# A change to a kernel

A Trainium2 kernel in raw Bass for eight cores. Each change is traced through the code before it is run; then its result is given, and at the end why.

## The inputs

From the reference program:

~~~python
kernel_name = 'mk_prb_d1_jaxref_4096_1995b4'
~~~

The reference program's inputs, by name, type and shape, before any split over the cores:

~~~text
L0_attn_x: float32 [1, 8192, 4096]
L0_attn_Wq: float32 [4096, 4096]
L0_attn_bq: float32 [4096]
L0_attn_Wk: float32 [4096, 4096]
L0_attn_bk: float32 [4096]
L0_attn_Wv: float32 [4096, 4096]
L0_attn_bv: float32 [4096]
L0_attn_bias_weight: float32 [16, 3]
L0_ffn_weight: float32 [4096, 4096]
~~~

## The kernel

This version passes the check below. Parts that the changes do not touch are left out, as marked.

~~~python
import contextlib
import math
import numpy as np
import ml_dtypes
import concourse.bass as bass
import concourse.mybir as mybir
F32 = mybir.dt.float32
BF16 = mybir.dt.bfloat16
A = mybir.AluOpType
AX = mybir.AxisListType.X
ACT = mybir.ActivationFunctionType
BF = ml_dtypes.bfloat16
L = 8192
DM = 4096
FS = 512
HD = 256
NM = 16
KCH = 32
NG = 8
NS = 16
MCN = 64
EPS = 1e-5
MAGIC = 12582912.0
KB = 1024
LA = 2
WSLOT = 12
TM = 3
def _build_tables():
# ... lines 29 to 32 left out
    C = np.zeros((n, n, n), dtype=np.float32)
# ... lines 34 to 49 left out
def host_constants():
    C, rev, met = _build_tables()
    biv = C[:, :, [4, 5, 6]]
    scale = 1.0 / math.sqrt(HD)
    bivf = np.ascontiguousarray(biv.transpose(2, 0, 1).reshape(3, 64)).astype(np.float32)
    rconst = np.tile(np.repeat(rev, 8)[None, :], (2, 1)).astype(np.float32)
    dconst = np.tile((scale * np.diag(rev * met)).reshape(1, 64), (2, 1)).astype(np.float32)
    return dict(bivf=bivf, rconst=rconst, dconst=dconst)
def build():
    nc = bass.Bass("TRN2", target_bir_lowering=False)
    d_x = nc.dram_tensor("x", [L, DM], F32, kind="ExternalInput").ap()
    d_xf = nc.dram_tensor("xf", [32, 4, 128, 2048], F32, kind="ExternalInput").ap()
    d_id = nc.dram_tensor("ident", [128, 128], BF16, kind="ExternalInput").ap()
    d_xsl = nc.dram_tensor("xsl", [L, FS], F32, kind="ExternalInput").ap()
    d_wq = nc.dram_tensor("wq", [NG, 128, 4, 512], F32, kind="ExternalInput").ap()
    d_wk = nc.dram_tensor("wk", [NG, 128, 4, FS], F32, kind="ExternalInput").ap()
    d_wv = nc.dram_tensor("wv", [NG, 128, 4, FS], F32, kind="ExternalInput").ap()
    d_wf = nc.dram_tensor("wf", [DM, DM], F32, kind="ExternalInput").ap()
    d_wfs = nc.dram_tensor("wfs", [NG, 128, 4, FS], F32, kind="ExternalInput").ap()
    d_bq = nc.dram_tensor("bq", [128, 4], F32, kind="ExternalInput").ap()
    d_bk = nc.dram_tensor("bk", [128, 4], F32, kind="ExternalInput").ap()
    d_bv = nc.dram_tensor("bv", [1, FS], F32, kind="ExternalInput").ap()
    d_bwT = nc.dram_tensor("bwT", [3, 2], F32, kind="ExternalInput").ap()
    d_bivf = nc.dram_tensor("bivf", [3, 64], F32, kind="ExternalInput").ap()
    d_rc = nc.dram_tensor("rconst", [2, 64], F32, kind="ExternalInput").ap()
    d_dc = nc.dram_tensor("dconst", [2, 64], F32, kind="ExternalInput").ap()
    d_out = nc.dram_tensor("out", [L, FS], F32, kind="ExternalOutput").ap()
    d_kscr = nc.dram_tensor("k_scr", [FS, L], BF16, kind="Internal").ap()
    d_qscr = nc.dram_tensor("q_scr", [FS, L], BF16, kind="Internal").ap()
    d_vscr = nc.dram_tensor("v_scr", [L, FS], BF16, kind="Internal").ap()
    d_rows = nc.dram_tensor("rows_scr", [3, L], F32, kind="Internal").ap()
    d_y0 = nc.dram_tensor("y0_scr", [L, HD], F32, kind="Internal").ap()
    ARENA_PP = 207 * KB + 512
    arena = nc.sbuf_tensor("arena", [128, ARENA_PP], mybir.dt.uint8).__enter__()
    base = nc.lookup_mloc(arena).addr
    def at(name, shape, dtype, off):
        end = off + int(np.prod(shape[1:])) * mybir.dt.size(dtype)
        assert end <= ARENA_PP, (name, end)
        return nc.alloc_sbuf_tensor_at(name, shape, dtype, offset=base + off)
    RA, RB, RC, RD, RE, RF = (0, 32 * KB, 64 * KB + 256, 96 * KB + 256, 128 * KB + 256, 160 * KB + 256)
    RG = RF + 32 * KB
# ... lines 91 to 94 left out
    V_res = at("Vres", [128, MCN, HD + 2], BF16, RB)
    wiT = at("wiT", [128, KCH, FS], BF16, RC)
    xn = [at(f"xn{i}", [128, KCH, 512], BF16, (RD, RE)[i]) for i in range(2)]
    wsum = [at(f"wsum{i}", [128, 16, 256], BF16, RD + 8 * KB * i) for i in range(3)]
    xa = [at(f"xa{i}", [128, 16, 128], BF16, RD + 24 * KB + 4 * KB * i) for i in range(10)]
    wqb = [at(f"wqb{i}", [128, 4, 512], BF16, RE + 4 * KB * i) for i in range(8)]
    wkl = [at(f"wkl{i}", [128, 2048], F32, (RE if i < 4 else RB - 32 * KB) + 8 * KB * i) for i in range(8)]
    ring = [at(f"ring{i}", [128, 2048], F32, RF + 8 * KB * i) for i in range(4)]
# ... lines 103 to 111 left out
    expS = [at(f"expS{i}", [128, 512], BF16, RF + 24 * KB + KB * i) for i in range(4)]
    q2 = [at(f"q2{i}", [128, 2, 512], BF16, RF + 28 * KB + 2 * KB * i) for i in range(2)]
    accs = at("accs", [128, 4, HD + 1], F32, RG + 4 * KB)
    xs = [at(f"xs{i}", [128, HD], F32, RE + 28 * KB + KB * i) for i in range(4)]
    yt = [at(f"yt{i}", [128, FS], F32, RF + 16 * KB + 2 * KB * i) for i in range(4)]
    _pk = [RG + 8 * KB + 256]
    def sb(n, s, d):
        off = _pk[0]
        t = at(n, s, d, off)
        _pk[0] = off + ((int(np.prod(s[1:])) * mybir.dt.size(d) + 31) // 32) * 32
        return t
# ... lines 123 to 129 left out
    tmpa = sb("tmpa", [128, 4], F32)
    tmpb = sb("tmpb", [128, 4], F32)
    tmpr = sb("tmpr", [128, 4], F32)
    nsx = sb("nsx", [128, 64], F32)
    assert _pk[0] <= RG + 12 * KB
    _pk[0] = RG + 12 * KB
    stat = sb("stat", [128, NM, 4, 4], F32)
    sx_all = sb("sx_all", [128, 64], F32)
# ... lines 138 to 161 left out
    pb = [es.enter_context(nc.psum_tensor(f"pb{i}", [128, 512], F32)) for i in range(8)]
# ... lines 163 to 165 left out
    def sem(name):
        return es.enter_context(nc.semaphore(name))
# ... lines 168 to 194 left out
    s_sr, s_ex, s_pv, s_ac, s_ae = sem("SCORE"), sem("EXP"), sem("PV"), sem("ACCDONE"), sem("ACCEV")
    s_l2 = [sem(f"L2LD{i}") for i in range(3)]
    s_t2 = sem("TILE2")
    s_xit = [sem(f"XITOK{h}") for h in range(2)]
    s_xs2 = sem("XISUMS")
    s_xs = [sem(f"XSLD{i}") for i in range(4)]
    s_xb, s_nrm = sem("XSBIAS"), sem("NORMALISED")
    s_yst = [sem(f"Y0ST{i}") for i in range(4)]
# ... lines 203 to 206 left out
    s_yb, s_y = sem("YBIAS"), sem("YFFN")
    s_ff = sem("FFNMM")
# ... lines 209 to 213 left out
    def units_of(m):
        if m < 4:
            return range(16 + 5 * (m - 2), 21 + 5 * (m - 2))
        return range(26 + 4 * (m - 4), min(30 + 4 * (m - 4), 4 * NM))
# ... lines 218 to 229 left out
    def ring_free(t):
        if t[0] == "tm":
            u = 4 * t[1] + t[2] // 2
            if t[1] >= TM:
                return (s_rg, ranged(u)) if early_range(t[1], t[2] // 2) else (s_bs, 2 * u + t[2] % 2 + 1)
            return (s_xnt[1], u + 1) if t[2] % 2 else (s_tg, 8 * u + 8)
        if t[0] == "fm":
            return s_xc, 8 * (t[1] - TM) + t[2] + 1
        if t[0] == "wq":
            return s_wqc, t[2] + 1
        return s_wvc, t[2] + 1
    def landed(t):
        if t[0] == "tm" and t[1] == 0 and t[2] >= 4:
            return s_tf[t[2] - 4], 16
        if t[0] in ("wq", "wv"):
            return (s_wql if t[0] == "wq" else s_wvl)[t[2]], 16
        n = pos[t]
        return s_ld[n % 4], 16 * (n // 4 + 1 - (3 if t[1] else 0))
    def tm_tile(m, g):
        if m == 0 and g >= 4:
            return first[g - 4], firstb[g - 4]
        n = pos["tm", m, g]
        return ring[n % 4], ringb[n % 4]
    def wq_tile(g):
        return first[g - 4] if g >= 4 else ring[pos["wq", 0, g] % 4]
    def early_range(m, lc):
        return m >= 7 and lc < 2
    def ranged(u):
        return sum(early_range(v // 4, v % 4) for v in range(u + 1))
    tiles2, nwf = [], 0
    for s in range(NS):
        per = [("tm", s, g) for g in range(8) if not early_range(s, g // 2)]
# ... lines 262 to 265 left out
        if s == WSLOT:
            per += [("wi", 0, g) for g in range(8)]
        if s > WSLOT:
            per += [("xi", 0, g) for g in range(4) if g // 2 == s - WSLOT - 1]
        tiles2.append(per)
    assert nwf == 64
    flat2 = [t for per in tiles2 for t in per]
    pos2 = {t: n for n, t in enumerate(flat2)}
    others = [t for t in flat2 if t[0] != "xi"]
    def ring2_free(t):
        if t[0] == "xi":
            return s_xit[1], 8 * t[1] + t[2] + 1
        return s_t2, others.index(t) + 1
    flat3 = [("xi", lt, g) for lt in range(NS) for g in range(8) if lt or g >= 4]
    pos3 = {t: n for n, t in enumerate(flat3)}
    products = dict(M1=("S1", "T1", ((0, 0, 1), (1, 1, 1))), M2=("S2", "B11", ((1, 0, 1), (1, 1, -1))),
                    M3=("A11", "T3", ((0, 1, 1), (1, 1, 1))), M4=("A22", "T4", ((0, 0, 1), (1, 0, 1))),
                    M5=("S5", "B22", ((0, 0, -1), (0, 1, 1))), M6=("S6", "T6", ((1, 1, 1),)),
                    M7=("S7", "T7", ((0, 0, 1),)))
    groups = ((("M5", "M1"), ("M2", "M7"), ("M3", "M4"), ("M6",)),
              (("M2", "M6"), ("M5", "M1"), ("M7", "M3"), ("M4",)))
    place = (dict(A11=0, A22=1, A12=2, S7=2, A21=3, S6=3, S5=4, S1=5, S2=6),
             dict(A11=7, A22=8, A12=9, S7=9, A21=4, S6=4, S5=5, S1=6, S2=2))
    ffn_at = {0: 0, 16: 1, 22: 2, 28: 3, 34: 4, 40: 5, 46: 6, 52: 7}
    def left(p, name):
        return xa[place[p][name]]
    def right(name):
        if name in ("T1", "T6", "T7"):
            return wsum[("T1", "T6", "T7").index(name)]
        a, b = dict(B11=(0, 0), T3=(0, 1), T4=(1, 0), B22=(1, 1))[name]
        return wiT[:, 16 * a:16 * a + 16, 256 * b:256 * b + 256]
    def norm_bank(m, j):
        return 7 if m == 1 else 6 + j % 2
    def tr_bank(m, t):
        return t_bank[m][t % len(t_bank[m])]
    def pv_done(i):
        s, mc = divmod(i, MCN)
        return (s_ac, 4 * (s + 1)) if mc == MCN - 1 else (s_pv, 63 * s + mc + 1)
    def xi_part(g):
        return g if g < 4 else (2, 3, 0, 1)[g - 4]
    def tile_src(t):
        kind, m, g = t
        if kind == "fm":
            return d_xf[2 * m + g % 2, g // 2]
        if kind == "xi":
            return d_xf[2 * m + g // 4, xi_part(g)]
        if kind == "tm":
            r = (4 * m + g // 2) * 128
            return d_x[r:r + 128, (g % 2) * 2048:(g % 2 + 1) * 2048]
        if kind == "wf":
            return d_wf[(g // 2) * 128:(g // 2 + 1) * 128, (g % 2) * 2048:(g % 2 + 1) * 2048]
        return {"wk": d_wk, "wv": d_wv, "wq": d_wq, "wi": d_wfs}[kind][g].rearrange("p a b -> p (a b)")
    def chunks(t, width):
        return t[:].rearrange("p (a b) -> p a b", b=width)
    def load(e, t):
        n = pos[t]
        if n >= 4:
            e.wait_ge(*ring_free(tiles[n - 4]))
        e.dma_start(out=ring[n % 4][:], in_=tile_src(t)).then_inc(landed(t)[0], 16)
    def sync_prog(e):
# ... lines 326 to 337 left out
        def k_chunk(h, c):
            e.dma_start(out=K_res[:, :, c * 1024:(c + 1) * 1024],
                        in_=d_kscr[h * HD:(h + 1) * HD, c * 1024:(c + 1) * 1024].rearrange(
                            "(a p) t -> p a t", p=128)).then_inc(s_kc[c], 16)
        def v_chunk(h, c):
            e.dma_start(out=V_res[:, 8 * c:8 * c + 8, 0:HD],
                        in_=d_vscr[c * 1024:(c + 1) * 1024, h * HD:(h + 1) * HD].rearrange(
                            "(a p) f -> p a f", p=128)).then_inc(s_vc[c], 16)
        def q_load(s):
            h, lt = divmod(s, NS)
            e.dma_start(out=q2[s % 2][:], in_=d_qscr[h * HD:(h + 1) * HD, lt * 512:(lt + 1) * 512].rearrange(
                "(a p) t -> p a t", p=128)).then_inc(s_q2[s % 2], 16)
# ... lines 350 to 366 left out
        for s in range(NS):
# ... lines 368 to 370 left out
            for k, t in enumerate(tiles2[s]):
                n = pos2[t]
                if n >= 3:
                    e.wait_ge(*ring2_free(flat2[n - 3]))
                e.dma_start(out=ring[n % 3][:], in_=tile_src(t)).then_inc(s_l2[n % 3], 16)
                if k == 1:
                    for lc in range(4):
                        r = s * 512 + lc * 128
                        if s >= 1:
                            e.wait_ge(s_yst[lc], 16 * s)
                        else:
                            e.wait_ge(s_pg, 12 * NM)
                        e.dma_start(out=xs[lc][:], in_=d_xsl[r:r + 128, 0:HD]).then_inc(s_xs[lc], 16)
        for c in range(8):
            i = 15 * MCN + 8 * c + 7
# ... lines 386 to 389 left out
        def y_load(lt, lc):
            r = lt * 512 + lc * 128
            if lt:
                e.wait_ge(s_out[lc], 16 * lt)
            e.wait_ge(s_yst[lc], 16 * (lt + 1))
            e.dma_start(out=yt[lc][:, 0:HD], in_=d_y0[r:r + 128, :]).then_inc(s_yl[lc], 16)
            e.dma_start(out=yt[lc][:, HD:FS], in_=d_xsl[r:r + 128, HD:FS]).then_inc(s_yl[lc], 16)
        def load3(t):
            n = pos3[t]
            if n >= 2:
                e.wait_ge(*ring2_free(flat3[n - 2]))
            e.dma_start(out=ring[n % 2][:], in_=tile_src(t)).then_inc(s_l3[n % 2], 16)
        e.wait_ge(s_t2, len(others))
        e.wait_ge(s_xit[1], 4)
        for s in range(NS, 2 * NS):
            lt = s - NS
            e.wait_ge(s_sr, MCN * s)
            if s + 1 < 2 * NS:
                q_load(s + 1)
            todo = [("xi", lt, g) for g in range(4, 8)] + [("xi", lt + 1, g) for g in range(4) if lt + 1 < NS]
            load3(todo[0])
            load3(todo[1])
            for lc in range(4):
                y_load(lt, lc)
            for t in todo[2:]:
                load3(t)
        for lc in range(4):
            e.wait_ge(s_out[lc], 16 * NS)
    def vector_prog(e):
        nv = [0]
        def then_self(inst):
            nv[0] += 1
            inst.then_inc(s_vself, 1)
        def wait_self():
            e.wait_ge(s_vself, nv[0])
# ... lines 425 to 427 left out
        def bilinear():
            e.wait_ge(s_cst, 16 * 7)
            e.wait_ge(s_amm, 1)
            then_self(e.tensor_mul(out=c_A[:], in0=pb[7][0:2, 0:64], in1=c_rc[:]))
            wait_self()
            then_self(e.tensor_add(out=c_A[:], in0=c_A[:], in1=c_dc[:]))
            then_self(e.tensor_copy(out=bqTb[:], in_=bqT[:]))
            wait_self()
            e.tensor_copy(out=c_Abf[:], in_=c_A[:]).then_inc(s_abf, 1)
        def range_half(src, g, last):
            then_self(e.reduce_max(out=mx2[:, g % 2, g // 2:g // 2 + 1], in_=src, axis=AX))
            e.tensor_reduce(out=mn2[:, g % 2, g // 2:g // 2 + 1], in_=src, axis=AX, op=A.min).then_inc(last, 1)
        def moments(m, lc):
# ... lines 441 to 443 left out
            for h in range(2):
                e.wait_ge(*landed(("tm", m, 2 * lc + h)))
                src = tm_tile(m, 2 * lc + h)[0]
                for i in range(4):
# ... lines 448 to 451 left out
                    else:
                        inst.then_inc(s_bs, 1)
            wait_self()
            e.wait_ge(s_bs, 2 * u + 2)
# ... lines 456 to 458 left out
        def means(m, lc):
            u = 4 * m + lc
            e.wait_ge(s_mv, u + 1)
            e.tensor_copy(out=stat[:, m, 1, lc:lc + 1], in_=st_mv[:, u % 8, 0:1]).then_inc(s_mean, 1)
        def rstds(m, lc):
            u = 4 * m + lc
            e.wait_ge(s_sd, u + 1)
            e.reciprocal(out=stat[:, m, 0, lc:lc + 1], in_=st_sd[:, u % 8:u % 8 + 1]).then_inc(s_rs, 1)
# ... lines 467 to 497 left out
        def norm_sum(m, j):
            e.wait_ge(s_sq, 8 * m + 2 * j + 2)
            if 4 * m + j >= 2:
                e.wait_ge(s_nm, 4 * m + j - 1)
            e.tensor_tensor(out=sqs[j % 2][:], in0=sq[0][:], in1=sq[1][:], op=A.add).then_inc(s_sqs, 1)
        def norm_max(m, j):
            e.wait_ge(s_nm, 4 * m + j + 1)
            e.reduce_max(out=nmx[:, j, m:m + 1], in_=pb[norm_bank(m, j)][:], axis=AX).then_inc(s_nr, 1)
        def centre(m, g):
            t = ring[pos["fm", m, g] % 4]
            p, part = g % 2, g // 2
            e.wait_ge(*landed(("fm", m, g)))
            if g == 0:
                e.wait_ge(s_bcm, 16 * (m - TM + 1))
                e.wait_ge(s_pg, 12 * (m - 1))
            e.tensor_tensor(out=xn[m % 2][:, 8 * part:8 * part + 8, 256 * p:256 * p + 256],
                            in0=chunks(t, 256), in1=bc[:, 1:2, 256 * p:256 * p + 256].broadcast_to([128, 8, 256]),
                            op=A.subtract).then_inc(s_xc, 1)
        def scale(m, r):
            n = 12 * m + r
            if r == 0:
                e.wait_ge(s_bcr, 16 * (m - TM + 1))
            e.wait_ge(s_pg, n + 1)
            e.tensor_tensor(out=pb[n % 6][:], in0=pb[n % 6][:], in1=bc[:, 0, :], op=A.mult).then_inc(s_sc, 1)
        def unit_stats(u):
            moments(u // 4, u % 4)
            means(u // 4, u % 4)
            spread(u // 4, u % 4)
        for lc in range(4):
# ... lines 527 to 529 left out
        def wq_cast(g):
            e.wait_ge(*landed(("wq", 0, g)))
            if g == 0:
                e.wait_ge(s_wkc, 8)
            e.tensor_copy(out=wqb[g][:], in_=chunks(wq_tile(g), 512)).then_inc(s_wqc, 1)
        def fold_evict(k):
            e.wait_ge(s_fold, k + 1)
            e.tensor_copy(out=wqT[:, k, :], in_=pb[f_bank[k % 4]][:]).then_inc(s_fev[1], 1)
# ... lines 538 to 552 left out
        for lc in range(4):
# ... lines 554 to 569 left out
        for lc in range(4):
# ... lines 571 to 595 left out
        then_self(e.reduce_max(out=nqk[:, 0:1], in_=nmx[:, 0:2, :].rearrange("p a b -> p (a b)"), axis=AX))
        e.reduce_max(out=nqk[:, 1:2], in_=nmx[:, 2:4, :].rearrange("p a b -> p (a b)"), axis=AX).then_inc(s_nq, 1)
        e.wait_ge(s_nsq, 1)
        then_self(e.tensor_mul(out=eb[:], in0=nsr[:, 0:1], in1=nsr[:, 1:2]))
# ... lines 600 to 602 left out
        def normalise(s):
            h, lt = divmod(s, NS)
            for lc in range(4):
                e.wait_ge(s_ae, 4 * s + lc + 1)
                then_self(e.reciprocal(out=rec[:, lc:lc + 1], in_=accs[:, lc, HD:HD + 1]))
            for lc in range(4):
                dst = xs[lc][:] if h == 0 else yt[lc][:, HD:FS]
                if lc == 0:
                    wait_self()
                e.wait_ge(*((s_xb, 4 * lt + lc + 1) if h == 0 else (s_y, 8 * (lt + 1))))
                e.scalar_tensor_tensor(out=dst, in0=accs[:, lc, 0:HD], scalar=rec[:, lc:lc + 1], in1=dst,
                                       op0=A.mult, op1=A.add).then_inc(s_nrm, 1)
        def stats2_end(s):
            wait_self()
            mean, rstd = stat[:, s, 1, :], stat[:, s, 0, :]
            hi, lo = stat[:, s, 2, :], stat[:, s, 3, :]
            cols = slice(4 * s, 4 * s + 4)
            late = slice(2, 4) if early_range(s, 0) else slice(0, 4)
            then_self(e.tensor_max(out=hi[:, late], in0=mx2[:, 0, late], in1=mx2[:, 1, late]))
            then_self(e.tensor_tensor(out=lo[:, late], in0=mn2[:, 0, late], in1=mn2[:, 1, late], op=A.min))
            wait_self()
            then_self(e.tensor_sub(out=tmpa[:], in0=hi, in1=mean))
            then_self(e.tensor_sub(out=tmpb[:], in0=mean, in1=lo))
            wait_self()
            then_self(e.tensor_max(out=tmpa[:], in0=tmpa[:], in1=tmpb[:]))
            wait_self()
            then_self(e.tensor_mul(out=tmpa[:], in0=tmpa[:], in1=rstd))
            wait_self()
            then_self(e.tensor_scalar(out=sx_all[:, cols], in0=tmpa[:], scalar1=1.0 / 127.0, scalar2=1e-8,
                                      op0=A.mult, op1=A.max))
            wait_self()
            then_self(e.reciprocal(out=tmpr[:], in_=sx_all[:, cols]))
            wait_self()
            e.tensor_mul(out=rmul[:, cols], in0=tmpr[:], in1=rstd).then_inc(s_rm, 1)
        def weight_mean():
            e.wait_ge(*ring2_free(("wf", 0, 63)))
            e.reduce_sum(out=wft[:], in_=wfp[:], axis=AX).then_inc(s_wfs, 1)
        def weight_scale():
            e.wait_ge(s_wfm, 1)
            then_self(e.tensor_scalar_mul(out=s_wcol[:], in0=pb[7][:, 0:1], scalar1=1.0 / (DM * DM)))
            wait_self()
            then_self(e.tensor_scalar_add(out=r_wcol[:], in0=s_wcol[:], scalar1=1e-8))
            wait_self()
            then_self(e.reciprocal(out=r_wcol[:], in_=r_wcol[:]))
            wait_self()
        def wi_group(t, g):
            then_self(e.tensor_scalar(out=t, in0=t, scalar1=r_wcol[:], scalar2=1.0,
                                      op0=A.mult, op1=A.min))
            wait_self()
            then_self(e.tensor_scalar(out=t, in0=t, scalar1=-1.0, scalar2=MAGIC, op0=A.max, op1=A.add))
            wait_self()
            e.tensor_scalar(out=wiT[:, 4 * g:4 * g + 4, :], in0=t, scalar1=MAGIC, scalar2=None,
                            op0=A.subtract).then_inc(s_t2, 1)
        def wi_sums():
            e.wait_ge(*ring2_free(("wi", 0, 7)))
            b11, b12, b21, b22 = right("B11"), right("T3"), right("T4"), right("B22")
            then_self(e.tensor_tensor(out=right("T1")[:], in0=b11, in1=b22, op=A.add))
            then_self(e.tensor_tensor(out=right("T6")[:], in0=b11, in1=b12, op=A.add))
            then_self(e.tensor_tensor(out=right("T7")[:], in0=b21, in1=b22, op=A.add))
            wait_self()
            then_self(e.tensor_tensor(out=b12, in0=b12, in1=b22, op=A.subtract))
            then_self(e.tensor_tensor(out=b21, in0=b21, in1=b11, op=A.subtract))
            wait_self()
        def xi_sums(lt, p):
            for q in range(2):
                e.wait_ge(s_xit[q], 8 * lt + 4 * p + 4)
            a11, a12, a21, a22 = (left(p, n) for n in ("A11", "A12", "A21", "A22"))
            done = 8 * lt + 1 if p else 8 * (lt - 1) + 5
            if p or lt:
                e.wait_ge(s_ff, done)
            then_self(e.tensor_tensor(out=left(p, "S5")[:], in0=a11[:], in1=a12[:], op=A.add))
            if p or lt:
                e.wait_ge(s_ff, done + 1)
            then_self(e.tensor_tensor(out=left(p, "S1")[:], in0=a11[:], in1=a22[:], op=A.add))
            then_self(e.tensor_tensor(out=left(p, "S2")[:], in0=a21[:], in1=a22[:], op=A.add))
            wait_self()
            then_self(e.tensor_tensor(out=a12[:], in0=a12[:], in1=a22[:], op=A.subtract))
            then_self(e.tensor_tensor(out=a21[:], in0=a21[:], in1=a11[:], op=A.subtract))
            wait_self()
            e.engine_nop().then_inc(s_xs2, 1)
        def xi_tile(t, lt, g):
            p, part = g // 4, xi_part(g)
            h = part // 2
            e.wait_ge(s_bc2, 16 * (lt + 1))
            x_ = chunks(t, 256)
            cols = slice(256 * p, 256 * p + 256)
            then_self(e.tensor_tensor(out=x_, in0=x_, in1=bc[:, 0:1, cols].broadcast_to([128, 8, 256]), op=A.subtract))
            wait_self()
            then_self(e.tensor_tensor(out=x_, in0=x_, in1=bc[:, 1:2, cols].broadcast_to([128, 8, 256]), op=A.mult))
            wait_self()
            if p == 0 and lt:
                e.wait_ge(s_ff, 8 * (lt - 1) + (5 if h else 4))
            elif p == 1:
                if lt or h == 0:
                    e.wait_ge(s_ff, 8 * lt if h else 8 * lt + 1)
                if lt == 0 and h:
                    for c in range(4):
                        e.wait_ge(s_yst[c], 16 * NS)
            for q in range(2):
                buf = left(p, "A" + "12"[q] + "12"[h])
                e.tensor_scalar(out=buf[:, 8 * (part % 2):8 * (part % 2) + 8, :], in0=x_[:, :, 128 * q:128 * q + 128],
                                scalar1=MAGIC, scalar2=MAGIC, op0=A.add, op1=A.subtract).then_inc(s_xit[q], 1)
        for s in range(NS):
            if s == WSLOT:
                weight_scale()
            for k, t in enumerate(tiles2[s]):
# ... lines 709 to 722 left out
                if t == ("tm", s, 7):
                    e.wait_ge(*ring2_free(t))
                    stats2_end(s)
                if t == ("wf", 0, 63):
                    weight_mean()
                if t == ("wi", 0, 7):
                    wi_sums()
            if s == NS - 1:
                xi_sums(0, 0)
        wait_self()
        then_self(e.tensor_scalar_mul(out=sx_all[:], in0=sx_all[:], scalar1=s_wcol[:]))
        wait_self()
        then_self(e.tensor_scalar_mul(out=nsx[:], in0=sx_all[:], scalar1=-1.0))
        wait_self()
        def xi_next(lt, g):
            n = pos3["xi", lt, g]
            e.wait_ge(s_l3[n % 2], 16 * (n // 2 + 1))
            xi_tile(ring[n % 2], lt, g)
        def ffn_out(lt, i):
            n = 8 * lt + i
            p = i // 4
            e.wait_ge(s_ff, n + 1)
            e.wait_ge(s_yb, 4 * lt + 2 * p + 2)
            if n:
                e.wait_ge(s_y, n)
            parts = [(c, t) for c, name in enumerate(groups[p][i % 4]) for t in products[name][2]]
            for c, (tok, half, sign) in parts:
                lc = 2 * p + tok
                dst = yt[lc][:, half * HD:(half + 1) * HD]
                col = 4 * lt + lc
                wait_self()
                inst = e.scalar_tensor_tensor(out=dst, in0=pb[7][:, c * HD:(c + 1) * HD],
                                              scalar=(sx_all if sign > 0 else nsx)[:, col:col + 1], in1=dst,
                                              op0=A.mult, op1=A.add)
                if (c, (tok, half, sign)) == parts[-1]:
                    inst.then_inc(s_y, 1)
                else:
                    then_self(inst)
        for lt in range(NS):
            normalise(NS + lt - 1)
            for p in range(2):
                nxt = (lt, 1) if p == 0 else (lt + 1, 0)
                more = nxt[0] < NS
                for i in range(4):
                    if more and i < 2:
                        xi_next(nxt[0], 4 * nxt[1] + 2 * i)
                        xi_next(nxt[0], 4 * nxt[1] + 2 * i + 1)
                    if more and i == 2:
                        xi_sums(*nxt)
                    ffn_out(lt, 4 * p + i)
        normalise(2 * NS - 1)
    def scalar_prog(e):
        def std(m, lc):
            u = 4 * m + lc
            e.wait_ge(s_mv, u + 1)
            if u >= 8:
                e.wait_ge(s_rs, u - 7)
            e.activation(out=st_sd[:, u % 8:u % 8 + 1], in_=st_mv[:, u % 8, 1:2], func=ACT.Sqrt, bias=c_eps[:]).then_inc(s_sd, 1)
        def evict(m, r):
# ... lines 782 to 808 left out
            else:
                dst = d_vscr[m * 512 + (r - 8) * 128:m * 512 + (r - 7) * 128, :]
            e.dma_start(out=dst, in_=ob[sl][:]).then_inc(s_ob[sl], 16)
        def wk_cast(g):
            e.wait_ge(s_wkl[g], 16)
            if g == 7:
                e.wait_ge(s_tdma, 16 * 32)
            e.copy(out=wkT[:, 4 * g:4 * g + 4, :], in_=chunks(wkl[g], 512)).then_inc(s_wkc, 1)
        def tr_evict(m, lc):
            for q in range(8):
                t = 8 * (4 * m + lc) + q
                e.wait_ge(s_tg, t + 1)
                e.copy(out=xn[m % 2][:, 4 * q:4 * q + 4, lc * 128:(lc + 1) * 128],
                       in_=pb[tr_bank(m, t)][:].rearrange("p (a b) -> p a b", b=128)).then_inc(s_te, 1)
        for lc in range(4):
            std(0, lc)
# ... lines 825 to 829 left out
        e.wait_ge(s_bqm, 1)
        e.copy(out=bqe[:], in_=pb[7][:, 0:4]).then_inc(s_bqe, 1)
        for k in range(0, 32, 2):
            e.wait_ge(s_fold, k + 1)
# ... lines 834 to 845 left out
        for lc in range(4):
# ... lines 847 to 852 left out
        for lc in range(4):
# ... lines 854 to 869 left out
        def acc_evict(s):
            for lc in range(4):
                e.wait_ge(s_ac, 4 * s + lc + 1)
                if s:
                    e.wait_ge(s_nrm, 4 * (s - 1) + lc + 1)
                else:
                    e.wait_ge(s_ob[lc], 16 * 48)
                e.copy(out=accs[:, lc, :], in_=pb[lc][:, 0:HD + 1]).then_inc(s_ae, 1)
# ... lines 878 to 886 left out
    def tensor_prog(e):
        e.wait_ge(s_cst, 16 * 7)
        e.matmul(pb[7][0:2, 0:64], c_bwT[:], c_bivf[:], start=True, stop=True).then_inc(s_amm, 1)
        def bias_mm():
            e.wait_ge(s_tdma, 16 * 32)
            e.wait_ge(s_abf, 1)
            for j in range(4):
                inst = e.matmul(pb[7][:, j:j + 1], c_T[:, (j // 2) * 128:(j // 2 + 1) * 128], bqTb[:, j:j + 1],
                                start=True, stop=True)
            inst.then_inc(s_bqm, 1)
        def bank_free(n):
            if n >= 6:
                e.wait_ge(s_ev, n - 5)
                k = n - 6
                m, r = divmod(k, 12)
                if r < 8:
                    e.wait_ge(s_sq, 8 * m + r + 1)
        def proj_group(m, r, w, k):
            n = 12 * m + r
            c = r % 4
            cols = slice(c * 128, (c + 1) * 128)
            x_ = xn[m % 2]
            if r < 8:
                lhs, rhs = w[:, k, cols], x_[:, k, :]
            else:
                lhs, rhs = x_[:, k, cols], w[:, k, :]
            return e.matmul(pb[n % 6][:], lhs, rhs, start=(k == 0), stop=(k == KCH - 1))
        def streamed(m, r0, w, ready):
            for r in range(r0, r0 + 4):
                bank_free(12 * m + r)
            for g in range(8):
                ready(g)
                for k in range(4 * g, 4 * g + 4):
                    for r in range(r0, r0 + 4):
                        inst = proj_group(m, r, w, k)
                        if k == KCH - 1:
                            inst.then_inc(s_pg, 1)
# ... lines 924 to 941 left out
        def transpose_unit(m, lc):
            for q in range(8):
                transpose_group(m, 8 * (4 * m + lc) + q)
        def by_group(m, r, w):
            bank_free(12 * m + r)
            for k in range(KCH):
                if m == 1 and r % 2 == 0 and k % 4 == 0:
                    transpose_group(2, 8 * (8 + r // 2 - 2) + k // 4)
                if m >= TM and r == 0 and k % 8 == 0:
                    e.wait_ge(s_xc, 8 * (m - TM) + 2 * (k // 8) + 2)
                inst = proj_group(m, r, w, k)
            inst.then_inc(s_pg, 1)
        def norm_mm(m, j):
            q = 4 * m + j
            e.wait_ge(s_sqs, q + 1)
            if q >= 2:
                e.wait_ge(s_nr, q - 1)
            if m == 1:
                e.wait_ge(s_nr, q)
            if q == 8:
                e.wait_ge(s_te, 96)
            e.matmul(pb[norm_bank(m, j)][:], ones_b[:], sqs[j % 2][:], start=True, stop=True).then_inc(s_nm, 1)
# ... lines 964 to 983 left out
        def tokens_ready(m):
            e.wait_ge(s_te, 32 * (m + 1))
# ... lines 986 to 1000 left out
        def k_ready0(g):
            e.wait_ge(s_wkc, g + 1)
        def q_ready0(g):
            if g + 2 < 8:
                fold(g + 2)
            for i in range(2):
                e.wait_ge(s_fev[i], 2 * (g + 1))
        def v_ready0(g):
            e.wait_ge(s_wvc, g + 1)
            if g >= 6:
                norm_mm(0, g - 4)
# ... lines 1012 to 1034 left out
        def qk(i):
            s, mc = divmod(i, MCN)
            if mc == 0:
                e.wait_ge(s_q2[s % 2], 16 * (s // 2 + 1))
            if s in (0, NS) and mc % 8 == 0:
                e.wait_ge(s_kc[mc // 8], 16 * (s // NS + 1))
            if i == 0:
                e.wait_ge(s_nr, 4 * NM)
            if i == 1:
                e.wait_ge(s_ev, 12 * NM)
            if i >= 3:
                e.wait_ge(s_ex, i - 2)
            for d in range(2):
                inst = e.matmul(pb[s_bank[i % 3]][:], K_res[:, d, mc * 128:(mc + 1) * 128], q2[s % 2][:, d, :],
                                start=(d == 0), stop=(d == 1))
            inst.then_inc(s_sr, 1)
        def pv(i):
            s, mc = divmod(i, MCN)
            e.wait_ge(s_ex, i + 1)
            if i == 0:
                e.wait_ge(s_one, 1)
            if s in (0, NS) and mc % 8 == 0:
                e.wait_ge(s_vc[mc // 8], 16 * (s // NS + 1))
            for lc in range(4):
                if mc == 0 and s:
                    e.wait_ge(s_ae, 4 * (s - 1) + lc + 1)
                inst = e.matmul(pb[lc][:, 0:HD + 1], expS[i % 4][:, lc * 128:(lc + 1) * 128], V_res[:, mc, 0:HD + 1],
                                start=(mc == 0), stop=(mc == MCN - 1))
                if mc == MCN - 1:
                    inst.then_inc(s_ac, 1)
            if mc < MCN - 1:
                inst.then_inc(s_pv, 1)
        def ffn(lt, i):
            n = 8 * lt + i
            p = i // 4
            if n == 0:
                e.wait_ge(*ring2_free(("wi", 0, 7)))
            if i % 4 == 0:
                e.wait_ge(s_xs2, 2 * lt + p + 1)
            if n:
                e.wait_ge(s_y, n)
            names = groups[p][i % 4]
            for c, name in enumerate(names):
                fa, fb = left(p, products[name][0]), right(products[name][1])
                for k in range(16):
                    inst = e.matmul(pb[7][:, c * HD:(c + 1) * HD], fa[:, k, :], fb[:, k, :],
                                    start=(c == 0 and k == 0), stop=(c == len(names) - 1 and k == 15))
            inst.then_inc(s_ff, 1)
        NI = 2 * NS * MCN
        for i in range(LA):
            qk(i)
        for i in range(NI):
            s, mc = divmod(i, MCN)
            if i == WSLOT * MCN:
                e.wait_ge(s_wfs, 1)
                e.matmul(pb[7][:, 0:1], ones_f[:], wft[:], start=True, stop=True).then_inc(s_wfm, 1)
            if s >= NS and mc in ffn_at:
                ffn(s - NS, ffn_at[mc])
            if i + LA < NI:
                qk(i + LA)
            pv(i)
    def gpsimd_prog(e):
        for dst, src in ((c_bwT, d_bwT), (c_bivf, d_bivf), (c_rc, d_rc), (c_dc, d_dc), (bkT, d_bk), (bqT, d_bq),
                         (c_id, d_id)):
            e.dma_start(out=dst[:], in_=src).then_inc(s_cst, 16)
        e.wait_ge(*landed(("tm", 0, 5)))
        for g in range(8):
# ... lines 1102 to 1109 left out
        rows = d_rows.rearrange("k (m c p) -> k m p c", c=4, p=128)
        def row_store(k, m, ready, done):
            e.wait_ge(ready, 4 * m + 4)
            e.dma_start(out=rows[k, m], in_=stat[:, m, k, :], allow_slow_non_contiguous=True).then_inc(done, 16)
        def row_load(k, m, done, landed_at, there):
            e.wait_ge(done, landed_at)
            e.dma_start(out=bc[:, k, :], in_=d_rows[k, m * 512:(m + 1) * 512].rearrange(
                "(a b) -> a b", a=1).partition_broadcast(128)).then_inc(there, 16)
# ... lines 1118 to 1133 left out
        e.wait_ge(s_pg, 12 * 15 + 8)
        e.memset(V_res[:, :, HD:HD + 2], 1.0).then_inc(s_one, 1)
        e.wait_ge(s_nr, 4 * NM)
        e.dma_start(out=bv_bc[:], in_=d_bv[0:1, :].partition_broadcast(128)).then_inc(s_bvl, 16)
        e.wait_ge(s_bvl, 16)
        def y0_store(s):
            for lc in range(4):
                r = s * 512 + lc * 128
                e.wait_ge(s_nrm, 4 * s + lc + 1)
                e.dma_start(out=d_y0[r:r + 128, :], in_=xs[lc][:]).then_inc(s_yst[lc], 16)
        def ffn_rows(lt):
            e.wait_ge(s_rowm, 16 * NM)
            e.wait_ge(s_rowf, 16 * (NS if lt else 1))
            if lt:
                e.wait_ge(s_xit[1], 8 * lt)
            e.dma_start(out=bc[:], in_=d_rows[1:3, lt * 512:(lt + 1) * 512].partition_broadcast(128)
                        ).then_inc(s_bc2, 16)
        for s in range(NS):
            if s:
                y0_store(s - 1)
            for lc in range(4):
                e.wait_ge(s_xs[lc], 16 * (s + 1))
                e.tensor_tensor(out=xs[lc][:], in0=xs[lc][:], in1=bv_bc[:, 0:HD], op=A.add).then_inc(s_xb, 1)
            e.wait_ge(s_rm, s + 1)
            e.dma_start(out=rows[2, s], in_=rmul[:, 4 * s:4 * s + 4],
# ... lines 1159 to 1161 left out
        def out_store(lt, lc):
            n = 4 * lt + lc
            r = lt * 512 + lc * 128
            e.wait_ge(s_nrm, 64 + n + 1)
            e.dma_start(out=d_out[r:r + 128, :], in_=yt[lc][:]).then_inc(s_out[lc], 16)
        def y_bias(lt, lc):
            e.wait_ge(s_yl[lc], 32 * (lt + 1))
            e.tensor_tensor(out=yt[lc][:, HD:FS], in0=yt[lc][:, HD:FS], in1=bv_bc[:, HD:FS],
                            op=A.add).then_inc(s_yb, 1)
        y0_store(NS - 1)
        for lt in range(NS):
            for lc in range(4):
                if lt:
                    out_store(lt - 1, lc)
            for lc in range(4):
                y_bias(lt, lc)
            if lt + 1 < NS:
                ffn_rows(lt + 1)
        for lc in range(4):
            out_store(NS - 1, lc)
    with nc.Block() as block:
# ... lines 1183 to 1199 left out
    def by_feature(w):
        return np.ascontiguousarray(w.T.reshape(NG, 4, 128, FS).transpose(0, 2, 1, 3))
# ... lines 1202 to 1224 left out
def assemble(results):
    return np.concatenate([np.asarray(r["out"]) for r in results],
                          axis=1).reshape(1, L, DM)
from concourse.bass_utils import run_bass_kernel_spmd
_NC_CACHE = {}
def kernel(**inputs):
    maps = make_in_maps(inputs, ncore=8)
    if "nc" not in _NC_CACHE:
        _NC_CACHE["nc"] = build()
    nc = _NC_CACHE["nc"]
    res = run_bass_kernel_spmd(nc, maps, core_ids=list(range(8)))
    return assemble(res.results)
~~~

## The check

Each version is built for the chip and then run in the instruction-level simulator with its race detector on. The run must end, and the outputs must be finite and agree with the reference within bounds. A version can fail by a data race, a semaphore race, a deadlock, NaN or inf, wrong values, a read of memory that it has not written, or a refusal by the build. The simulator fills memory that was never written with NaN and refuses most reads of bytes that still belong to an earlier tile. The race detector takes semaphore waits and drains, with what follows from them, as order. Queue order serves between TensorE's matmuls and transposes, except in the row-tile case below; on another engine it does not order a compute instruction's write after an earlier compute instruction's read, whatever the distance. It also counts as data races, when nothing orders them, two engines on one PSUM bank and 32-partition quadrant, reads included; two matmuls from different row tiles of one tiling mode into one bank and quadrant; and two Pool instructions in which different Q7 cores both read or both write the same 16 partitions, the cores being counted from each operand's start partition. A wait on an engine's compute instruction covers its earlier compute instructions. Most reads of SBUF or PSUM bytes last written under another tensor's name are refused, padding included.

## Change 1, to the kernel above

~~~diff
--- before.py
+++ after.py
@@ -95,8 +95,7 @@
     V_res = at("Vres", [128, MCN, HD + 2], BF16, RB)
     wiT = at("wiT", [128, KCH, FS], BF16, RC)
     xn = [at(f"xn{i}", [128, KCH, 512], BF16, (RD, RE)[i]) for i in range(2)]
-    wsum = [at(f"wsum{i}", [128, 16, 256], BF16, RD + 8 * KB * i) for i in range(3)]
-    xa = [at(f"xa{i}", [128, 16, 128], BF16, RD + 24 * KB + 4 * KB * i) for i in range(10)]
+    xi = [at(f"xi{i}", [128, KCH, 512], BF16, (RD, RE)[i]) for i in range(2)]
     wqb = [at(f"wqb{i}", [128, 4, 512], BF16, RE + 4 * KB * i) for i in range(8)]
     wkl = [at(f"wkl{i}", [128, 2048], F32, (RE if i < 4 else RB - 32 * KB) + 8 * KB * i) for i in range(8)]
     ring = [at(f"ring{i}", [128, 2048], F32, RF + 8 * KB * i) for i in range(4)]
@@ -112,7 +111,7 @@
     expS = [at(f"expS{i}", [128, 512], BF16, RF + 24 * KB + KB * i) for i in range(4)]
     q2 = [at(f"q2{i}", [128, 2, 512], BF16, RF + 28 * KB + 2 * KB * i) for i in range(2)]
     accs = at("accs", [128, 4, HD + 1], F32, RG + 4 * KB)
-    xs = [at(f"xs{i}", [128, HD], F32, RE + 28 * KB + KB * i) for i in range(4)]
+    xs = [at(f"xs{i}", [128, HD], F32, RE + KB * i) for i in range(4)]
     yt = [at(f"yt{i}", [128, FS], F32, RF + 16 * KB + 2 * KB * i) for i in range(4)]
     _pk = [RG + 8 * KB + 256]
     def sb(n, s, d):
@@ -130,7 +129,6 @@
     tmpa = sb("tmpa", [128, 4], F32)
     tmpb = sb("tmpb", [128, 4], F32)
     tmpr = sb("tmpr", [128, 4], F32)
-    nsx = sb("nsx", [128, 64], F32)
     assert _pk[0] <= RG + 12 * KB
     _pk[0] = RG + 12 * KB
     stat = sb("stat", [128, NM, 4, 4], F32)
@@ -195,8 +193,7 @@
     s_sr, s_ex, s_pv, s_ac, s_ae = sem("SCORE"), sem("EXP"), sem("PV"), sem("ACCDONE"), sem("ACCEV")
     s_l2 = [sem(f"L2LD{i}") for i in range(3)]
     s_t2 = sem("TILE2")
-    s_xit = [sem(f"XITOK{h}") for h in range(2)]
-    s_xs2 = sem("XISUMS")
+    s_xit = sem("XIPART")
     s_xs = [sem(f"XSLD{i}") for i in range(4)]
     s_xb, s_nrm = sem("XSBIAS"), sem("NORMALISED")
     s_yst = [sem(f"Y0ST{i}") for i in range(4)]
@@ -266,7 +263,7 @@
         if s == WSLOT:
             per += [("wi", 0, g) for g in range(8)]
         if s > WSLOT:
-            per += [("xi", 0, g) for g in range(4) if g // 2 == s - WSLOT - 1]
+            per += [("xi", 0, g) for g in range(8) if g // 4 == s - WSLOT - 1]
         tiles2.append(per)
     assert nwf == 64
     flat2 = [t for per in tiles2 for t in per]
@@ -274,26 +271,10 @@
     others = [t for t in flat2 if t[0] != "xi"]
     def ring2_free(t):
         if t[0] == "xi":
-            return s_xit[1], 8 * t[1] + t[2] + 1
+            return s_xit, 8 * t[1] + t[2] + 1
         return s_t2, others.index(t) + 1
-    flat3 = [("xi", lt, g) for lt in range(NS) for g in range(8) if lt or g >= 4]
+    flat3 = [("xi", lt, g) for lt in range(1, NS) for g in range(8)]
     pos3 = {t: n for n, t in enumerate(flat3)}
-    products = dict(M1=("S1", "T1", ((0, 0, 1), (1, 1, 1))), M2=("S2", "B11", ((1, 0, 1), (1, 1, -1))),
-                    M3=("A11", "T3", ((0, 1, 1), (1, 1, 1))), M4=("A22", "T4", ((0, 0, 1), (1, 0, 1))),
-                    M5=("S5", "B22", ((0, 0, -1), (0, 1, 1))), M6=("S6", "T6", ((1, 1, 1),)),
-                    M7=("S7", "T7", ((0, 0, 1),)))
-    groups = ((("M5", "M1"), ("M2", "M7"), ("M3", "M4"), ("M6",)),
-              (("M2", "M6"), ("M5", "M1"), ("M7", "M3"), ("M4",)))
-    place = (dict(A11=0, A22=1, A12=2, S7=2, A21=3, S6=3, S5=4, S1=5, S2=6),
-             dict(A11=7, A22=8, A12=9, S7=9, A21=4, S6=4, S5=5, S1=6, S2=2))
-    ffn_at = {0: 0, 16: 1, 22: 2, 28: 3, 34: 4, 40: 5, 46: 6, 52: 7}
-    def left(p, name):
-        return xa[place[p][name]]
-    def right(name):
-        if name in ("T1", "T6", "T7"):
-            return wsum[("T1", "T6", "T7").index(name)]
-        a, b = dict(B11=(0, 0), T3=(0, 1), T4=(1, 0), B22=(1, 1))[name]
-        return wiT[:, 16 * a:16 * a + 16, 256 * b:256 * b + 256]
     def norm_bank(m, j):
         return 7 if m == 1 else 6 + j % 2
     def tr_bank(m, t):
@@ -301,14 +282,12 @@
     def pv_done(i):
         s, mc = divmod(i, MCN)
         return (s_ac, 4 * (s + 1)) if mc == MCN - 1 else (s_pv, 63 * s + mc + 1)
-    def xi_part(g):
-        return g if g < 4 else (2, 3, 0, 1)[g - 4]
     def tile_src(t):
         kind, m, g = t
         if kind == "fm":
             return d_xf[2 * m + g % 2, g // 2]
         if kind == "xi":
-            return d_xf[2 * m + g // 4, xi_part(g)]
+            return d_xf[2 * m + g // 4, g % 4]
         if kind == "tm":
             r = (4 * m + g // 2) * 128
             return d_x[r:r + 128, (g % 2) * 2048:(g % 2 + 1) * 2048]
@@ -400,19 +379,17 @@
                 e.wait_ge(*ring2_free(flat3[n - 2]))
             e.dma_start(out=ring[n % 2][:], in_=tile_src(t)).then_inc(s_l3[n % 2], 16)
         e.wait_ge(s_t2, len(others))
-        e.wait_ge(s_xit[1], 4)
+        e.wait_ge(s_xit, 8)
         for s in range(NS, 2 * NS):
             lt = s - NS
             e.wait_ge(s_sr, MCN * s)
             if s + 1 < 2 * NS:
                 q_load(s + 1)
-            todo = [("xi", lt, g) for g in range(4, 8)] + [("xi", lt + 1, g) for g in range(4) if lt + 1 < NS]
-            load3(todo[0])
-            load3(todo[1])
             for lc in range(4):
+                if lt + 1 < NS:
+                    load3(("xi", lt + 1, 2 * lc))
+                    load3(("xi", lt + 1, 2 * lc + 1))
                 y_load(lt, lc)
-            for t in todo[2:]:
-                load3(t)
         for lc in range(4):
             e.wait_ge(s_out[lc], 16 * NS)
     def vector_prog(e):
@@ -609,7 +586,7 @@
                 dst = xs[lc][:] if h == 0 else yt[lc][:, HD:FS]
                 if lc == 0:
                     wait_self()
-                e.wait_ge(*((s_xb, 4 * lt + lc + 1) if h == 0 else (s_y, 8 * (lt + 1))))
+                e.wait_ge(s_xb if h == 0 else s_y, 4 * lt + lc + 1)
                 e.scalar_tensor_tensor(out=dst, in0=accs[:, lc, 0:HD], scalar=rec[:, lc:lc + 1], in1=dst,
                                        op0=A.mult, op1=A.add).then_inc(s_nrm, 1)
         def stats2_end(s):
@@ -653,36 +630,8 @@
             wait_self()
             e.tensor_scalar(out=wiT[:, 4 * g:4 * g + 4, :], in0=t, scalar1=MAGIC, scalar2=None,
                             op0=A.subtract).then_inc(s_t2, 1)
-        def wi_sums():
-            e.wait_ge(*ring2_free(("wi", 0, 7)))
-            b11, b12, b21, b22 = right("B11"), right("T3"), right("T4"), right("B22")
-            then_self(e.tensor_tensor(out=right("T1")[:], in0=b11, in1=b22, op=A.add))
-            then_self(e.tensor_tensor(out=right("T6")[:], in0=b11, in1=b12, op=A.add))
-            then_self(e.tensor_tensor(out=right("T7")[:], in0=b21, in1=b22, op=A.add))
-            wait_self()
-            then_self(e.tensor_tensor(out=b12, in0=b12, in1=b22, op=A.subtract))
-            then_self(e.tensor_tensor(out=b21, in0=b21, in1=b11, op=A.subtract))
-            wait_self()
-        def xi_sums(lt, p):
-            for q in range(2):
-                e.wait_ge(s_xit[q], 8 * lt + 4 * p + 4)
-            a11, a12, a21, a22 = (left(p, n) for n in ("A11", "A12", "A21", "A22"))
-            done = 8 * lt + 1 if p else 8 * (lt - 1) + 5
-            if p or lt:
-                e.wait_ge(s_ff, done)
-            then_self(e.tensor_tensor(out=left(p, "S5")[:], in0=a11[:], in1=a12[:], op=A.add))
-            if p or lt:
-                e.wait_ge(s_ff, done + 1)
-            then_self(e.tensor_tensor(out=left(p, "S1")[:], in0=a11[:], in1=a22[:], op=A.add))
-            then_self(e.tensor_tensor(out=left(p, "S2")[:], in0=a21[:], in1=a22[:], op=A.add))
-            wait_self()
-            then_self(e.tensor_tensor(out=a12[:], in0=a12[:], in1=a22[:], op=A.subtract))
-            then_self(e.tensor_tensor(out=a21[:], in0=a21[:], in1=a11[:], op=A.subtract))
-            wait_self()
-            e.engine_nop().then_inc(s_xs2, 1)
         def xi_tile(t, lt, g):
-            p, part = g // 4, xi_part(g)
-            h = part // 2
+            p, part = g // 4, g % 4
             e.wait_ge(s_bc2, 16 * (lt + 1))
             x_ = chunks(t, 256)
             cols = slice(256 * p, 256 * p + 256)
@@ -690,18 +639,13 @@
             wait_self()
             then_self(e.tensor_tensor(out=x_, in0=x_, in1=bc[:, 1:2, cols].broadcast_to([128, 8, 256]), op=A.mult))
             wait_self()
-            if p == 0 and lt:
-                e.wait_ge(s_ff, 8 * (lt - 1) + (5 if h else 4))
-            elif p == 1:
-                if lt or h == 0:
-                    e.wait_ge(s_ff, 8 * lt if h else 8 * lt + 1)
-                if lt == 0 and h:
-                    for c in range(4):
-                        e.wait_ge(s_yst[c], 16 * NS)
-            for q in range(2):
-                buf = left(p, "A" + "12"[q] + "12"[h])
-                e.tensor_scalar(out=buf[:, 8 * (part % 2):8 * (part % 2) + 8, :], in0=x_[:, :, 128 * q:128 * q + 128],
-                                scalar1=MAGIC, scalar2=MAGIC, op0=A.add, op1=A.subtract).then_inc(s_xit[q], 1)
+            if lt == 1 and g == 0:
+                for c in range(4):
+                    e.wait_ge(s_yst[c], 16 * NS)
+            if lt >= 2:
+                e.wait_ge(s_ff, 4 * (lt - 2) + 2 * p + 2)
+            e.tensor_scalar(out=xi[lt % 2][:, 8 * part:8 * part + 8, cols], in0=x_, scalar1=MAGIC, scalar2=MAGIC,
+                            op0=A.add, op1=A.subtract).then_inc(s_xit, 1)
         for s in range(NS):
             if s == WSLOT:
                 weight_scale()
@@ -725,51 +669,26 @@
                     stats2_end(s)
                 if t == ("wf", 0, 63):
                     weight_mean()
-                if t == ("wi", 0, 7):
-                    wi_sums()
-            if s == NS - 1:
-                xi_sums(0, 0)
         wait_self()
         then_self(e.tensor_scalar_mul(out=sx_all[:], in0=sx_all[:], scalar1=s_wcol[:]))
-        wait_self()
-        then_self(e.tensor_scalar_mul(out=nsx[:], in0=sx_all[:], scalar1=-1.0))
         wait_self()
         def xi_next(lt, g):
             n = pos3["xi", lt, g]
             e.wait_ge(s_l3[n % 2], 16 * (n // 2 + 1))
             xi_tile(ring[n % 2], lt, g)
-        def ffn_out(lt, i):
-            n = 8 * lt + i
-            p = i // 4
+        def ffn_out(lt, lc):
+            n = 4 * lt + lc
             e.wait_ge(s_ff, n + 1)
-            e.wait_ge(s_yb, 4 * lt + 2 * p + 2)
-            if n:
-                e.wait_ge(s_y, n)
-            parts = [(c, t) for c, name in enumerate(groups[p][i % 4]) for t in products[name][2]]
-            for c, (tok, half, sign) in parts:
-                lc = 2 * p + tok
-                dst = yt[lc][:, half * HD:(half + 1) * HD]
-                col = 4 * lt + lc
-                wait_self()
-                inst = e.scalar_tensor_tensor(out=dst, in0=pb[7][:, c * HD:(c + 1) * HD],
-                                              scalar=(sx_all if sign > 0 else nsx)[:, col:col + 1], in1=dst,
-                                              op0=A.mult, op1=A.add)
-                if (c, (tok, half, sign)) == parts[-1]:
-                    inst.then_inc(s_y, 1)
-                else:
-                    then_self(inst)
+            e.wait_ge(s_yb, n + 1)
+            e.scalar_tensor_tensor(out=yt[lc][:], in0=pb[7][:], scalar=sx_all[:, n:n + 1], in1=yt[lc][:],
+                                   op0=A.mult, op1=A.add).then_inc(s_y, 1)
         for lt in range(NS):
             normalise(NS + lt - 1)
-            for p in range(2):
-                nxt = (lt, 1) if p == 0 else (lt + 1, 0)
-                more = nxt[0] < NS
-                for i in range(4):
-                    if more and i < 2:
-                        xi_next(nxt[0], 4 * nxt[1] + 2 * i)
-                        xi_next(nxt[0], 4 * nxt[1] + 2 * i + 1)
-                    if more and i == 2:
-                        xi_sums(*nxt)
-                    ffn_out(lt, 4 * p + i)
+            for lc in range(4):
+                if lt + 1 < NS:
+                    xi_next(lt + 1, 2 * lc)
+                    xi_next(lt + 1, 2 * lc + 1)
+                ffn_out(lt, lc)
         normalise(2 * NS - 1)
     def scalar_prog(e):
         def std(m, lc):
@@ -1064,21 +983,16 @@
                     inst.then_inc(s_ac, 1)
             if mc < MCN - 1:
                 inst.then_inc(s_pv, 1)
-        def ffn(lt, i):
-            n = 8 * lt + i
-            p = i // 4
+        def ffn(lt, lc):
+            n = 4 * lt + lc
             if n == 0:
                 e.wait_ge(*ring2_free(("wi", 0, 7)))
-            if i % 4 == 0:
-                e.wait_ge(s_xs2, 2 * lt + p + 1)
+            e.wait_ge(s_xit, 8 * lt + 4 * (lc // 2) + 4)
             if n:
                 e.wait_ge(s_y, n)
-            names = groups[p][i % 4]
-            for c, name in enumerate(names):
-                fa, fb = left(p, products[name][0]), right(products[name][1])
-                for k in range(16):
-                    inst = e.matmul(pb[7][:, c * HD:(c + 1) * HD], fa[:, k, :], fb[:, k, :],
-                                    start=(c == 0 and k == 0), stop=(c == len(names) - 1 and k == 15))
+            for k in range(KCH):
+                inst = e.matmul(pb[7][:], xi[lt % 2][:, k, lc * 128:(lc + 1) * 128], wiT[:, k, :],
+                                start=(k == 0), stop=(k == KCH - 1))
             inst.then_inc(s_ff, 1)
         NI = 2 * NS * MCN
         for i in range(LA):
@@ -1088,8 +1002,8 @@
             if i == WSLOT * MCN:
                 e.wait_ge(s_wfs, 1)
                 e.matmul(pb[7][:, 0:1], ones_f[:], wft[:], start=True, stop=True).then_inc(s_wfm, 1)
-            if s >= NS and mc in ffn_at:
-                ffn(s - NS, ffn_at[mc])
+            if s >= NS and mc % 16 == 0:
+                ffn(s - NS, mc // 16)
             if i + LA < NI:
                 qk(i + LA)
             pv(i)
@@ -1145,7 +1059,7 @@
             e.wait_ge(s_rowm, 16 * NM)
             e.wait_ge(s_rowf, 16 * (NS if lt else 1))
             if lt:
-                e.wait_ge(s_xit[1], 8 * lt)
+                e.wait_ge(s_xit, 8 * lt)
             e.dma_start(out=bc[:], in_=d_rows[1:3, lt * 512:(lt + 1) * 512].partition_broadcast(128)
                         ).then_inc(s_bc2, 16)
         for s in range(NS):
@@ -1170,13 +1084,13 @@
                             op=A.add).then_inc(s_yb, 1)
         y0_store(NS - 1)
         for lt in range(NS):
+            if lt + 1 < NS:
+                ffn_rows(lt + 1)
             for lc in range(4):
                 if lt:
                     out_store(lt - 1, lc)
             for lc in range(4):
                 y_bias(lt, lc)
-            if lt + 1 < NS:
-                ffn_rows(lt + 1)
         for lc in range(4):
             out_store(NS - 1, lc)
     with nc.Block() as block:
~~~

### Trace

**1. The diff, in order.**
- Layout: `wsum` and `xa` go. `xi[0]`, `xi[1]` (`[128, 32, 512]` BF16, 32 KiB each) sit at RD and RE. `xs` moves from RE+28 KiB to RE. `nsx` goes.
- Semaphores: the two-element `s_xit` becomes one, and `s_xs2` goes.
- `tiles2`: slots 13 and 14 take four `xi` tiles each. `flat3` starts at lt=1. The product tables, `left`, `right` and `xi_part` go.
- Sync phase 3: two `load3` before each `y_load`.
- Vector: the `normalise` wait, `xi_tile`, `xi_next` order and `ffn_out` are rewritten; `wi_sums` and `xi_sums` go.
- Tensor: `ffn` becomes four groups of 32 matmuls per slot, at mc 0, 16, 32, 48.
- Pool: `ffn_rows` waits on the single `s_xit` and comes first in its loop.

**2. Layout.** `xi[1]` ends at RE+32 KiB = RF, so it meets `ring` without overlap. `xi[0]` ends at RE. `xs` fills RE to RE+4 KiB, inside `xi[1]`. Growth is nil. Some tensor declarations are left out, so only printed tenants can be checked here.

**3. Is `xs` at RE loaded while an older tenant is live?** The first load waits `e.wait_ge(s_pg, 12 * NM)`, 192 groups, the last reading `xn[15 % 2]` = `xn[1]`. That wait covers earlier TensorE work, so the fold's reads of `wqb` are over. `wkl[0..3]` were read by `wk_cast`, whose `s_wkc` the projections awaited. Later loads wait `s_yst[lc]` at 16*s. Each `xs` read follows its own DMA under its own name.

**4. Does `xi[1]` overwrite `xs` too early?** Its first write is at lt=1, g=0, after `for c in range(4): e.wait_ge(s_yst[c], 16 * NS)`. The sixteenth `y0_store` reads `xs` last, and the full increment means that DMA is finished. It needs `s_nrm` 64, supplied by `normalise(15)`, which Vector issues before its first `xi_next`. Later tiles of lt=1 follow the same wait on the same engine. The overlap is therefore ordered and the wait is reachable.

**5. `xi[0]` in phase 2.** Slot 13 has g=0..3 (`g // 4 == 0`), slot 14 has g=4..7, slot 15 none. RD's printed earlier tenant `xn[0]` was last read by m=14; Vector's `scale(15, r)` awaited `s_pg` 181 and more. `xi_tile` waits `s_bc2` 16. The Pool line issuing `ffn_rows(0)` is left out, as is Vector's dispatch of `xi` tiles; the signature `xi_tile(t, lt, g)` is unchanged. One row load covers 512 tokens, both p halves, so g=4..7 needs no second load.

**6. Indices.** g gives p=g//4, part=g%4; the source is `d_xf[2 * m + g // 4, g % 4]`. Output is `xi[lt % 2][:, 8*part:8*part+8, 256*p:256*p+256]`, shape 128×8×256, equal to `x_`. This is the layout `centre` uses for `xn`. Eight tiles fill 32×512 exactly. In `ffn`, lc=0,1 read columns 0..255 and lc=2,3 read 256..511.

**7. Can `ffn` read an unfinished tile or have one overwritten?** It waits `s_xit >= 8*lt + 4*(lc//2) + 4`: for lt=0, 4 then 8; for lt=1, 12 then 16; for lt=15, 124 then 128. One increment per tile in Vector order gives these counts. Overwriting at lt=2 waits `s_ff >= 2` for p=0 and 4 for p=1, precisely lc 0,1 and lc 2,3 of lt=0. At lt=15 the values are 54 and 56, the matching groups of lt=13.

**8. PSUM and arithmetic.** Each group fills `pb[7]`, 512 FP32 = 2 KiB, one bank; `start=(k == 0)` and `stop` at 31 make one accumulation group. The next group waits `s_y` = n, after `ffn_out` n-1 read the bank. At n=0 the wait on `wi` tile 7 follows `weight_scale`'s read. With `wi_sums` gone, `wiT` keeps its plain quantised blocks, which direct multiplication needs. `ffn_out` has one PSUM input, a `[P,1]` scalar and an SBUF input; legal. `sx_all` is scaled by `s_wcol` and followed by `wait_self`. Every former `nsx` use is removed in the printed code.

**9. `yt`.** `ffn_out` waits `s_yb >= 4*lt+lc+1`; `y_bias` waited 32 per round, so both DMAs of that row have landed. `normalise(16)` waits `s_y` 1..4, and `normalise(31)` 61..64, so its read of `dst` follows the corresponding FFN write by semaphore. `out_store` waits `s_nrm`, and the next `y_load` waits `s_out`. All 512 columns are written before each store.

**10. Ring and `bc`.** Sync enters phase 3 after all `s_t2` and `s_xit` 8, freeing ring slots 0, 1 and slot 2's bytes under `yt`. `flat3` has 120 tiles; n=2 waits tile (1,0), `s_xit` 9; n=8 waits (1,6), 15; n=119 waits (15,5), 126. Vector waits `s_l3[n%2]` at 16*(n//2+1), with the next increment issued only after that tile's consumption. `ffn_rows(lt)` waits `s_xit` 8*lt, so both `bc` reads of the earlier round are complete; it cannot race `s_bc2` for the same reason.

**11. Can the new order deadlock?** At round 0, Pool issues `ffn_rows(1)` on `s_xit` 8, already reached. Sync loads (1,0),(1,1), then `y_load(0,0)`; Vector consumes them, then `ffn_out(0,0)` uses `ffn(0,0)` and `y_bias(0,0)`. Load (1,2) needs `s_xit` 9, already supplied. At round 1, `ffn_rows(2)` needs 16, supplied by round 0's lc=3; `normalise(16)` precedes the xi tiles and frees `out_store(0,lc)`, hence `y_load(1,lc)`. A middle round repeats this. TensorE's `ffn(1,1)` needs `s_y` 5; Vector's preceding tiles need only `s_ff` 2. Round 15 has no loads or row copy and ends with `out_store(15)`. No cycle appears.

**12. Removed waits.** `s_xs2` loses both its increments and its TensorE wait. The old pieces' `s_ff` waits are replaced by step 7's; no printed wait keeps a removed count. In `xi_tile`, the two in-place operations are still separated by `wait_self`.

**13. Forecast.** The riskiest new access is Vector writing `xi[1]` over the moved `xs`; the four `s_yst` waits at `lt == 1 and g == 0` close it. The buffer turnover, rows, bank and loops also close. The residual risk lies in unseen declarations or dispatch lines. A pass is expected.

Verdict before the run: it passes the check (chance of passing: 93 in 100).

### Result

The version passed the check. It also gave the right result on a Trainium2 chip.

## Why change 1 passed

A near version deadlocked:

~~~text
DeadlockException: Deadlock detected!
simulate(): machine quiescent with 5 timeline(s) still parked — deadlock:
  Core 0: DVE waits for PL, PL waits for SP, SP waits for DVE.
  Core 0: DVE is stuck at I-5072 (EventSemaphore, just before kernel.py:638): FFNBC (Sem160) is 16 and must be >= 32. PL I-41481 (DMACopy, kernel.py:1063) would add 16, but comes 9 instructions after I-41472, where PL is stuck; 14 more instructions would add to it.
[cut]
~~~

From that version to this one:

~~~diff
--- before.py
+++ after.py
@@ -1085,4 +1085,6 @@
         y0_store(NS - 1)
         for lt in range(NS):
+            if lt + 1 < NS:
+                ffn_rows(lt + 1)
             for lc in range(4):
                 if lt:
@@ -1090,6 +1092,4 @@
             for lc in range(4):
                 y_bias(lt, lc)
-            if lt + 1 < NS:
-                ffn_rows(lt + 1)
         for lc in range(4):
             out_store(NS - 1, lc)
~~~

One easy place to break is the order of Pool's loop against the Sync loads. Sync issues `load3` for tiles (1,0) and (1,1), then `y_load(0,0)`, then tile (1,2), which reuses a ring slot and waits `s_xit` 9. Phase 2 supplies only 8. The ninth comes from Vector's `xi_tile` on (1,0), behind `e.wait_ge(s_bc2, 16 * (lt + 1))`, that is 32. Only `ffn_rows(1)` brings `s_bc2` from 16 to 32, and besides the counts of the row stores it needs `s_xit` 8, already reached.

The passing version calls it first in the round. In the near version it follows all four `y_bias`, and `y_bias(0,1)` needs `y_load(0,1)`, which Sync issues only after tile (1,2). Hence DVE waits for PL, PL for SP, SP for DVE. The message shows FFNBC at 16 with 32 needed, and the `ffn_rows` copy 9 instructions past Pool's stop. That count fits the wait of `y_bias(0,1)`, the likely stop, since the message does not name it.

The rule comes from the code: a queue stalled at a wait issues nothing later. Later rounds hold too: `ffn_rows(lt + 1)` needs `s_xit` 8*(lt+1), which Vector supplies in round lt-1.

The trace in hindsight. The forecast was right. Step 11 decided it. Its "Load (1,2) needs `s_xit` 9, already supplied" holds because the trace has Vector consume tile (1,0) first; only 8 is supplied on entry to phase 3, and the ninth hangs on `ffn_rows(1)`, which the step does not say. Its "Round 15 has no loads" holds for the tile loads only, since `y_load(15, lc)` is still issued. So the trace cleared the loop without showing why `ffn_rows` must come before `y_bias`. Step 13 ranked a different access riskiest; the near run shows this order was at least as delicate. The other printed counts recompute. Step 5 leaned on the left-out Vector dispatch and on the unseen issue of `ffn_rows(0)`; step 2 on left-out declarations. The pass and the right chip result settle those doubts for the runs made.

To carry over. When a row copy and tile loads share a loop with bounded ring slots, check that the copy that frees the consumer is issued ahead of any wait on loads that stand behind the ring in the other queue.
